# A change to a kernel

A Trainium2 kernel in Tile for eight cores. Each change is traced through the code before it is run; then its result is given, and at the end why.

## The inputs

From the reference program:

~~~python
kernel_name = 'mk_seq_preln_d1_jaxref_r8_30e4da'
_drawn_inputs = setup_float32
def setup_float32(seed: int=0):
    np.random.seed(seed)
    _w = jnp.asarray
    def _L0_attn_setup():
        import math
        import jax, jax.numpy as jnp
        import numpy as np
        N_EMBD = 128
        N_HEAD = 16
        HEAD_DIM = N_EMBD // N_HEAD
        key = jax.random.key(0)
        k1, k2, k3, k4, k5 = jax.random.split(key, 5)
        B, T, C = (1, 512, N_EMBD)
        s = 1.0 / math.sqrt(C)
        return {'x': jax.random.normal(k1, (B, T, C), dtype=jnp.float32), 'w_qkv': jax.random.normal(k2, (C, 3 * C), dtype=jnp.float32) * s, 'b_qkv': jnp.zeros((3 * C,), dtype=jnp.float32), 'w_proj': jax.random.normal(k3, (C, C), dtype=jnp.float32) * s, 'b_proj': jnp.zeros((C,), dtype=jnp.float32)}
    _L0_attn_in = _L0_attn_setup()
    def _L0_ffn_setup():
        import jax, jax.numpy as jnp
        import numpy as np
        B, S, D, H, E = (4, 256, 128, 512, 8)
        THRESHOLD = 0.5
        key = jax.random.key(0)
        ks = jax.random.split(key, 7)
        s_in = 1.0 / np.sqrt(D)
        s_h = 1.0 / np.sqrt(H)
        return {'x': jax.random.normal(ks[0], (B, S, D), dtype=jnp.float32), 'Wg': jax.random.uniform(ks[1], (D, E), jnp.float32, -s_in, s_in), 'bg': jax.random.uniform(ks[2], (E,), jnp.float32, -s_in, s_in), 'W1': jax.random.uniform(ks[3], (E, D, H), jnp.float32, -s_in, s_in), 'b1': jax.random.uniform(ks[4], (E, H), jnp.float32, -s_in, s_in), 'W2': jax.random.uniform(ks[5], (E, H, D), jnp.float32, -s_h, s_h), 'b2': jax.random.uniform(ks[6], (E, D), jnp.float32, -s_h, s_h)}
    _L0_ffn_in = _L0_ffn_setup()
    _d = {'L0_attn_x': _L0_attn_in['x'], 'L0_attn_w_qkv': _L0_attn_in['w_qkv'], 'L0_attn_b_qkv': _L0_attn_in['b_qkv'], 'L0_attn_w_proj': _L0_attn_in['w_proj'], 'L0_attn_b_proj': _L0_attn_in['b_proj'], 'L0_ffn_Wg': _L0_ffn_in['Wg'], 'L0_ffn_bg': _L0_ffn_in['bg'], 'L0_ffn_W1': _L0_ffn_in['W1'], 'L0_ffn_b1': _L0_ffn_in['b1'], 'L0_ffn_W2': _L0_ffn_in['W2'], 'L0_ffn_b2': _L0_ffn_in['b2']}
    _x0 = _d['L0_attn_x']
    _d['L0_attn_x'] = jax.random.normal(jax.random.fold_in(jax.random.key(0), 1), (8, 512, 128), dtype=_x0.dtype)
    del _x0
    return _d
def setup_float32(seed=0):
    import zlib
    import numpy as np
    out = dict(_drawn_inputs(seed))
    spreads = {'L0_attn_b_qkv': (0.0, 0.1), 'L0_attn_b_proj': (0.0, 0.1)}
    factors = {}
    for name, (base, spread) in spreads.items():
        noise = np.random.default_rng([zlib.crc32(name.encode()), seed]).standard_normal(out[name].shape)
        drawn = base * np.exp(spread * noise) if base else spread * noise
        out[name] = jnp.asarray(drawn.astype(out[name].dtype))
    for name, factor in factors.items():
        out[name] = (out[name] * factor).astype(out[name].dtype)
    return out
def setup_inputs():
    return {k: jnp.asarray(v).astype(jnp.bfloat16) for k, v in setup_float32(0).items()}
~~~

## The kernel

This version passes the check below.

~~~python
import concourse.bass as bass
import concourse.tile as tile
from concourse import mybir
FP32 = mybir.dt.float32
BF16 = mybir.dt.bfloat16
U32 = mybir.dt.uint32
ALU = mybir.AluOpType
ACT = mybir.ActivationFunctionType
ENG = mybir.EngineType
GROUPS = [list(range(8))]
EPS = 1e-5
SCALE = 8.0 ** -0.5
def input_shard_spec():
    return {"L0_attn_x": (("core_a", "core_b", "hbm"), None, None)}
def kernel(tc, ins, outs):
    nc = tc.nc
    out = outs[0][:, :, :]
    x_in = ins["L0_attn_x"][0, :, :]
    w_qkv = ins["L0_attn_w_qkv"]
    b_qkv = ins["L0_attn_b_qkv"][:]
    w_proj = ins["L0_attn_w_proj"]
    b_proj = ins["L0_attn_b_proj"][:]
    Wg, bg = ins["L0_ffn_Wg"][:, :], ins["L0_ffn_bg"][:]
    W1, b1 = ins["L0_ffn_W1"][:, :, :], ins["L0_ffn_b1"][:, :]
    W2, b2 = ins["L0_ffn_W2"][:, :, :], ins["L0_ffn_b2"][:, :]
    with (
        tc.sbuf_pool(name="const", bufs=1) as cp,
        tc.psum_pool(name="ps", bufs=1) as pp,
        tc.manual_schedule(engines={ENG.PE, ENG.Activation, ENG.DVE, ENG.Pool, ENG.SP}),
    ):
        V_, G_, A_, P_ = nc.vector, nc.gpsimd, nc.scalar, nc.tensor
        xs = cp.tile([128, 4, 128], BF16, name="xs")
        wr = cp.tile([128, 384], BF16, name="wr")
        rb = cp.tile([128, 384], BF16, name="rb")
        bpb = cp.tile([128, 128], BF16, name="bpb")
        wproj = cp.tile([128, 128], BF16, name="wproj")
        wg = cp.tile([128, 8], BF16, name="wg")
        wg0 = cp.tile([128, 8], BF16, name="wg0")
        w1r = cp.tile([128, 8, 512], BF16, name="w1r")
        rb1 = cp.tile([128, 8, 512], BF16, name="rb1")
        w2 = cp.tile([128, 8, 4, 128], BF16, name="w2")
        b2s = cp.tile([8, 128], BF16, name="b2s")
        zt = cp.tile([8, 512], BF16, name="zt")
        mhalf = cp.tile([128, 4], FP32, name="mhalf")
        dummy = cp.tile([128, 1], FP32, name="dummy")
        ident = cp.tile([128, 128], BF16, name="ident")
        wq = cp.tile([128, 4, 4, 32], BF16, name="wq")
        wk = cp.tile([128, 4, 4, 32], BF16, name="wk")
        wv = cp.tile([128, 16, 9], BF16, name="wv")
        w1 = cp.tile([128, 8, 512], BF16, name="w1")
        xn = cp.tile([128, 4, 128], BF16, name="xn")
        xb = cp.tile([128, 4, 128], FP32, name="xb")
        xnT = [cp.tile([128, 128], BF16, name=f"xnT{b}") for b in range(4)]
        qT = [cp.tile([128, 4, 128], BF16, name=f"qT{b}") for b in range(4)]
        kT = [cp.tile([128, 4, 128], BF16, name=f"kT{b}") for b in range(4)]
        V = [cp.tile([128, 16, 9], BF16, name=f"V{b}") for b in range(4)]
        PT = {(qb, kb): cp.tile([128, 4, 4, 128], BF16, name=f"P{qb}{kb}") for qb in range(4) for kb in range(qb + 1)}
        at = [cp.tile([128, 16, 8], BF16, name=f"at{b}") for b in range(4)]
        x1s = [cp.tile([128, 128], FP32, name=f"x1s{b}") for b in range(4)]
        xn2 = [cp.tile([128, 128], BF16, name=f"xn2{b}") for b in range(4)]
        xT = [cp.tile([128, 128], BF16, name=f"xT{b}") for b in range(4)]
        wt = [cp.tile([128, 8], BF16, name=f"wt{b}") for b in range(4)]
        wT = [cp.tile([8, 128], BF16, name=f"wT{b}") for b in range(4)]
        wB = [cp.tile([128, 8, 128], BF16, name=f"wB{b}") for b in range(4)]
        mine = cp.tile([128, 4, 128], BF16, name="mine")
        xv = x_in.rearrange("(b p) c -> p b c", p=128)
        W1v = W1.rearrange("e d h -> d e h")
        W2v = W2.rearrange("e (p c) d -> p e c d", c=4)
        sy = nc.sync
        sy.dma_start(out=xs[:, 0:1], in_=xv[:, 0:1])
        A_.dma_start(out=wr[1:128], in_=w_qkv[1:128, :])
        sy.dma_start(out=rb[1:128], in_=w_qkv[0:1, :].to_broadcast([127, 384]))
        A_.dma_start(out=wr[0:1], in_=b_qkv.unsqueeze(0))
        sy.dma_start(out=xs[:, 1:4], in_=xv[:, 1:4])
        sy.dma_start(out=bpb[:], in_=b_proj.unsqueeze(0).to_broadcast([128, 128]))
        sy.dma_start(out=wproj[:], in_=w_proj[:, :])
        sy.dma_start(out=w1r[0:1], in_=b1.unsqueeze(0))
        sy.dma_start(out=w1r[1:128, 0:4], in_=W1v[1:128, 0:4])
        sy.dma_start(out=rb1[1:128, 0:4], in_=W1v[0:1, 0:4].to_broadcast([127, 4, 512]))
        sy.dma_start(out=wg[1:128], in_=Wg[1:128, :])
        sy.dma_start(out=wg[0:1], in_=bg.unsqueeze(0))
        sy.dma_start(out=wg0[:], in_=Wg[0:1, :].to_broadcast([128, 8]))
        V_.memset(zt[:].bitcast(U32), 0)
        sy.dma_start(out=rb1[0:1], in_=zt[:])
        sy.dma_start(out=w2[:, 0:4], in_=W2v[:, 0:4])
        sy.dma_start(out=w1r[1:128, 4:8], in_=W1v[1:128, 4:8])
        sy.dma_start(out=rb1[1:128, 4:8], in_=W1v[0:1, 4:8].to_broadcast([127, 4, 512]))
        sy.dma_start(out=b2s[:], in_=b2[:, :])
        sy.dma_start(out=w2[:, 4:8], in_=W2v[:, 4:8])
        V_.memset(wq[:].bitcast(U32), 0)
        V_.memset(wk[:].bitcast(U32), 0)
        V_.memset(wv[:], 0.0)
        V_.memset(wv[0:1, :, 8:9], 1.0)
        V_.memset(rb[0:1].bitcast(U32), 0)
        G_.memset(mhalf[:], -0.5)
        A_.activation(out=dummy[:], in_=mhalf[:, 0:1], func=ACT.Exp)
        G_.memset(ident[:], 0.0)
        G_.affine_select(out=ident[:], in_=ident[:], compare_op=ALU.not_equal, fill=1.0,
                         base=0, pattern=[[-1, 128]], channel_multiplier=1)
        G_.memset(xn[:, :, 0:1], 1.0)
        class Sched:
            LAT = {"PE": {"PE": 0.0, "ACT": 0.19, "DVE": 0.19, "Pool": 0.2},
                   "ACT": {"PE": 0.17, "ACT": 0.13, "DVE": 0.16, "Pool": 0.18},
                   "DVE": {"PE": 0.17, "ACT": 0.17, "DVE": 0.13, "Pool": 0.17},
                   "Pool": {"PE": 0.17, "ACT": 0.17, "DVE": 0.1, "Pool": 0.1}}
            def __init__(self):
                self.ops = {}
                self.banks = {"S": 1, "h": 2, "y": 1, "m": 1}
            def add(self, name, eng, dur, deps, fn, take=None, give=None, at=0.0, prio=0.0, mode=0):
                assert name not in self.ops, name
                self.ops[name] = dict(name=name, eng=eng, dur=dur, deps=deps, fn=fn, take=take, give=give, at=at, prio=prio, mode=mode)
            def run(self, free):
                ops = self.ops
                rank = {}
                users = {n: [] for n in ops}
                for n, o in ops.items():
                    for d in o["deps"]:
                        users[d].append(n)
                def height(n):
                    if n not in rank:
                        o = ops[n]
                        rank[n] = o["dur"] + max([self.LAT[o["eng"]][ops[u]["eng"]] + height(u) for u in users[n]], default=0.0)
                    return rank[n]
                for n in ops:
                    height(n)
                end, order, left = {}, [], dict(ops)
                slots = {t: [0.0] * k for t, k in self.banks.items()}
                held = {}
                mode = 0
                while left:
                    best = None
                    for n, o in left.items():
                        if any(d not in end for d in o["deps"]):
                            continue
                        if o["take"] and not slots[o["take"][0]]:
                            continue
                        t = max([free[o["eng"]], o["at"]] + [end[d] + self.LAT[ops[d]["eng"]][o["eng"]] for d in o["deps"]])
                        if o["take"]:
                            t = max(t, min(slots[o["take"][0]]))
                        if o["eng"] == "PE" and o["mode"] != mode:
                            t += 0.1
                        key = (round(t, 3), -(rank[n] + o["prio"]), n)
                        if best is None or key < best[0]:
                            best = (key, n, t)
                    assert best, ("stuck", list(left))
                    _, n, t = best
                    o = left.pop(n)
                    e = t + o["dur"]
                    end[n] = e
                    free[o["eng"]] = e
                    if o["eng"] == "PE":
                        mode = o["mode"]
                    if o["take"]:
                        tag, key = o["take"]
                        slots[tag].remove(min(slots[tag]))
                        held[tag, key] = True
                    if o["give"]:
                        held.pop(o["give"])
                        slots[o["give"][0]].append(e + 0.17)
                    order.append((t, n))
                self.order, self.end = order, end
                return [ops[n]["fn"] for _, n in sorted(order, key=lambda z: z[0])]
        s = Sched()
        add = s.add
        T = {}
        def tile_ps(key, shape, dt, tag, bufs=1):
            T[key] = pp.tile(shape, dt, name=key[0], tag=tag, bufs=bufs)
            return T[key]
        def tile_sb(key, shape, dt):
            T[key] = cp.tile(shape, dt, name="_".join(map(str, key)))
            return T[key]
        COL = 0.066
        COLD = 0.107
        st = cp.tile([128, 4, 6], FP32, name="st")
        mv = cp.tile([128, 4, 2], FP32, name="mv")
        rs1 = cp.tile([128, 4], FP32, name="rs1")
        def wview(t, lo):
            return t[:, lo:lo + 128].rearrange("p (g i d) -> p g i d", g=4, i=4)
        def vview(t):
            return t[:, 256:384].rearrange("p (h d) -> p h d", d=8)
        WARR, X0, X1 = 3.6, 2.2, 4.0
        add("wq", "DVE", 0.135, [], lambda: V_.tensor_tensor(out=wq[:, :, :, 0:8], in0=wview(wr, 0), in1=wview(rb, 0), op=ALU.subtract), at=WARR, prio=50)
        add("wk", "DVE", 0.135, [], lambda: V_.tensor_tensor(out=wk[:, :, :, 0:8], in0=wview(wr, 128), in1=wview(rb, 128), op=ALU.subtract), at=WARR, prio=49)
        add("wv", "DVE", 0.135, [], lambda: V_.tensor_tensor(out=wv[:, :, 0:8], in0=vview(wr), in1=vview(rb), op=ALU.subtract), at=WARR)
        add("xb", "Pool", 1.1, [], lambda: G_.tensor_tensor(out=xb[:], in0=xs[:], in1=bpb[:].unsqueeze(1).to_broadcast([128, 4, 128]), op=ALU.add), at=8.0)
        def rstd(rs, var):
            G_.tensor_scalar(out=rs, in0=var, scalar1=EPS, scalar2=None, op0=ALU.add)
            G_.tensor_tensor(out=rs, in0=rs, in1=mhalf[:, 0:rs.shape[-1]], op=ALU.pow)
        def ln1(bs, at):
            def stats(b):
                return lambda: V_.bn_stats(out=st[:, b], in_=xs[:, b])
            def aggr(b):
                return lambda: V_.bn_aggr(out=mv[:, b], in_=st[:, b])
            for b in bs:
                add(f"bn{b}", "DVE", 0.2, [], stats(b), at=at)
                add(f"ag{b}", "DVE", 0.075, [f"bn{b}"], aggr(b))
            lo, hi = bs[0], bs[-1] + 1
            add(f"rs{lo}", "Pool", 0.8, [f"ag{b}" for b in bs],
                lambda: rstd(rs1[:, lo:hi], mv[:, lo:hi, 1:2].rearrange("p b o -> p (b o)")))
        ln1([0], X0)
        ln1([1, 2, 3], X1)
        def qkv(b):
            c = 0.107
            src = f"rs{min(b, 1)}"
            add(f"nm{b}", "DVE", 0.22, [src], lambda: V_.tensor_scalar(
                out=xn[:, b, 1:128], in0=xs[:, b, 1:128], scalar1=mv[:, b, 0:1], scalar2=rs1[:, b:b + 1], op0=ALU.subtract, op1=ALU.mult))
            add(f"t{b}", "PE", c, [f"nm{b}"], lambda: P_.transpose(tile_ps(("pt", b), [128, 128], BF16, "m")[:], xn[:, b], ident[:]), take=("m", f"t{b}"))
            if b == 0:
                add(f"xt{b}", "ACT", 0.158, [f"t{b}"], lambda: A_.copy(out=xnT[b][:], in_=T["pt", b][:]), give=("m", f"t{b}"))
            else:
                add(f"xt{b}", "DVE", 0.131, [f"t{b}"], lambda: V_.tensor_copy(out=xnT[b][:], in_=T["pt", b][:]), give=("m", f"t{b}"))
            def mm(w, key):
                def go():
                    p = tile_ps((key, b), [128, 4, 128], FP32, "h", 2)
                    for g in range(4):
                        P_.matmul(p[:, g], w[:, g].rearrange("p i r -> p (i r)"), xnT[b][:], start=True, stop=True)
                return go
            add(f"q{b}", "PE", 4 * c, [f"xt{b}", "wq"], mm(wq, "pq"), take=("h", f"q{b}"))
            add(f"k{b}", "PE", 4 * c, [f"xt{b}", "wk"], mm(wk, "pk"), take=("h", f"k{b}"))
            add(f"qe{b}", "DVE", 0.6, [f"q{b}"], lambda: V_.tensor_copy(out=qT[b][:], in_=T["pq", b][:]), give=("h", f"q{b}"))
            if b in (0, 3):
                add(f"ke{b}", "ACT", 0.48, [f"k{b}"], lambda: A_.copy(out=kT[b][:], in_=T["pk", b][:]), give=("h", f"k{b}"))
            else:
                add(f"ke{b}", "DVE", 0.6, [f"k{b}"], lambda: V_.tensor_copy(out=kT[b][:], in_=T["pk", b][:]), give=("h", f"k{b}"))
            add(f"v{b}", "PE", 0.12, [f"xt{b}", "wv"], lambda: P_.matmul(
                tile_ps(("pv", b), [128, 144], FP32, "y")[:], xnT[b][:], wv[:].rearrange("p h d -> p (h d)"), start=True, stop=True), take=("y", f"v{b}"))
            add(f"ve{b}", "DVE", 0.215, [f"v{b}"], lambda: V_.tensor_copy(
                out=V[b][:].rearrange("p h d -> p (h d)"), in_=T["pv", b][:]), give=("y", f"v{b}"))
        for b in range(4):
            qkv(b)
        def attn(qb, kb):
            u = f"{qb}{kb}"
            P = PT[qb, kb]
            def mm():
                S = tile_ps(("S", qb, kb), [128, 4, 4, 128], FP32, "S")
                for g in range(4):
                    for i in range(4):
                        P_.matmul(S[:, i, g], kT[kb][32 * i:32 * i + 32, g], qT[qb][32 * i:32 * i + 32, g], start=True, stop=True)
            def ex(i):
                return lambda: A_.activation(out=P[:, i:i + 2], in_=T["S", qb, kb][:, i:i + 2], func=ACT.Exp, scale=SCALE)
            def mask(i):
                return lambda: G_.affine_select(out=P[:, i:i + 2], in_=P[:, i:i + 2], compare_op=ALU.is_ge, fill=0.0, base=0,
                                                pattern=[[0, 8], [1, 128]], channel_multiplier=-1)
            prev = f"{qb}{kb + 1}" if kb < qb else (f"{qb - 1}0" if qb else None)
            add("s" + u, "PE", 0.35, [f"qe{qb}", f"ke{kb}"] + (["eb" + prev] if prev else []), mm, take=("S", u), mode=1)
            add("ea" + u, "ACT", 0.904, ["s" + u], ex(0))
            add("eb" + u, "ACT", 0.904, ["s" + u, "ea" + u], ex(2), give=("S", u))
            if kb == qb:
                add("ma" + u, "Pool", 1.033, ["ea" + u], mask(0))
                add("mb" + u, "Pool", 1.033, ["eb" + u], mask(2))
        def pvs(qb):
            kbs = list(range(qb, -1, -1))
            parts = [kbs] if qb == 0 else [kbs[:-1], kbs[-1:]]
            def go(part, first, last):
                def f():
                    po = tile_ps(("po", qb), [128, 16, 9], FP32, "m") if first else T["po", qb]
                    for n, kb in enumerate(part):
                        for i in range(4):
                            for g in range(4):
                                h = 4 * g + i
                                P_.matmul(po[:, h], PT[qb, kb][:, i, g], V[kb][:, h], start=(first and n == 0 and i == 0 and g == 0),
                                          stop=(last and kb == 0), skip_group_check=True)
                return f
            for k, part in enumerate(parts):
                deps = [f"ve{kb}" for kb in part] + [f"eb{qb}{kb}" for kb in part]
                if qb in part:
                    deps += [f"ma{qb}{qb}", f"mb{qb}{qb}"]
                if k == 0 and qb:
                    deps.append(f"z{qb - 1}")
                if k == 1:
                    deps.append(f"pv{qb}0")
                add(f"pv{qb}{k}", "PE", 0.43 * len(part), deps, go(part, k == 0, k == len(parts) - 1),
                    take=("m", f"o{qb}") if k == 0 else None)
            add(f"rec{qb}", "DVE", 0.165, [f"pv{qb}{len(parts) - 1}"], lambda: V_.reciprocal(
                tile_sb(("rec", qb), [128, 16, 1], FP32)[:], T["po", qb][:, :, 8:9]))
            add(f"at{qb}", "DVE", 0.2, [f"rec{qb}"], lambda: V_.tensor_tensor(
                out=at[qb][:], in0=T["po", qb][:, :, 0:8], in1=T["rec", qb][:].to_broadcast([128, 16, 8]), op=ALU.mult), give=("m", f"o{qb}"))
        def prologue(qb):
            add(f"ta{qb}", "PE", COL, [f"at{qb}"], lambda: P_.transpose(
                tile_ps(("pa", qb), [128, 128], BF16, "m")[:], at[qb][:].rearrange("p h d -> p (h d)"), ident[:]), take=("m", f"ta{qb}"))
            add(f"ate{qb}", "DVE", 0.131, [f"ta{qb}"], lambda: V_.tensor_copy(
                out=tile_sb(("aT", qb), [128, 128], BF16)[:], in_=T["pa", qb][:]), give=("m", f"ta{qb}"))
            add(f"pj{qb}", "PE", COL, [f"ate{qb}"], lambda: P_.matmul(
                tile_ps(("pj", qb), [128, 128], FP32, "m")[:], T["aT", qb][:], wproj[:], start=True, stop=True), take=("m", f"pj{qb}"))
            add(f"x1{qb}", "DVE", 0.2, [f"pj{qb}", "xb"], lambda: V_.tensor_tensor(
                out=x1s[qb][:], in0=T["pj", qb][:], in1=xb[:, qb], op=ALU.add), give=("m", f"pj{qb}"))
            add(f"bs{qb}", "DVE", 0.2, [f"x1{qb}"], lambda: V_.bn_stats(out=tile_sb(("st2", qb), [128, 6], FP32)[:], in_=x1s[qb][:]))
            add(f"ba{qb}", "DVE", 0.075, [f"bs{qb}"], lambda: V_.bn_aggr(out=tile_sb(("mv2", qb), [128, 2], FP32)[:], in_=T["st2", qb][:]))
            add(f"rs2{qb}", "Pool", 0.78, [f"ba{qb}"], lambda: rstd(tile_sb(("rs2", qb), [128, 1], FP32)[:], T["mv2", qb][:, 1:2]), prio=20)
            add(f"c0{qb}", "Pool", 0.34, [f"rs2{qb}"], lambda: G_.tensor_scalar(
                out=tile_sb(("c0", qb), [128, 1], FP32)[:], in0=x1s[qb][:, 0:1], scalar1=T["mv2", qb][:, 0:1], scalar2=T["rs2", qb][:],
                op0=ALU.subtract, op1=ALU.mult))
            add(f"n2{qb}", "DVE", 0.256, [f"rs2{qb}"], lambda: V_.tensor_scalar(
                out=xn2[qb][:, 1:128], in0=x1s[qb][:, 1:128], scalar1=T["mv2", qb][:, 0:1], scalar2=T["rs2", qb][:], op0=ALU.subtract, op1=ALU.mult))
            add(f"tb{qb}", "PE", COL, [f"n2{qb}"], lambda: P_.transpose(
                tile_ps(("px", qb), [128, 128], BF16, "m")[:], xn2[qb][:], ident[:]), take=("m", f"tb{qb}"))
            add(f"xT{qb}", "DVE", 0.131, [f"tb{qb}"], lambda: V_.tensor_copy(out=xT[qb][:], in_=T["px", qb][:]), give=("m", f"tb{qb}"))
            add(f"pg{qb}", "PE", 0.02, [f"xT{qb}"], lambda: P_.matmul(
                tile_ps(("pg", qb), [128, 8], FP32, "m")[:], xT[qb][:], wg[:], start=True, stop=True), take=("m", f"pg{qb}"))
            add(f"z{qb}", "DVE", 0.138, [f"pg{qb}", f"c0{qb}"], lambda: V_.scalar_tensor_tensor(
                out=tile_sb(("z", qb), [128, 8], FP32)[:], in0=wg0[:], scalar=T["c0", qb][:], in1=T["pg", qb][:], op0=ALU.mult, op1=ALU.add),
                give=("m", f"pg{qb}"))
            add(f"th{qb}", "ACT", 0.1, [f"z{qb}"], lambda: A_.activation(
                out=tile_sb(("th", qb), [128, 8], FP32)[:], in_=T["z", qb][:], func=ACT.Tanh, scale=0.5), prio=20)
            add(f"pr{qb}", "DVE", 0.07, [f"th{qb}"], lambda: V_.tensor_scalar(
                out=tile_sb(("pr", qb), [128, 8], FP32)[:], in0=T["th", qb][:], scalar1=0.5, scalar2=0.5, op0=ALU.mult, op1=ALU.add))
            add(f"wt{qb}", "DVE", 0.08, [f"pr{qb}"], lambda: V_.scalar_tensor_tensor(
                out=wt[qb][:], in0=T["pr", qb][:], scalar=0.5, in1=T["pr", qb][:], op0=ALU.is_gt, op1=ALU.mult))
            for half in range(2):
                def bc(half=half):
                    p = tile_ps(("pw", qb, half), [128, 4, 128], FP32, "h", 2)
                    for j in range(4):
                        e = 4 * half + j
                        P_.matmul(p[:, j], wt[qb][:, e:e + 1].to_broadcast([128, 128]), ident[:], start=True, stop=True)
                add(f"wb{qb}{half}", "PE", 4 * COL, [f"wt{qb}"], bc, take=("h", f"wb{qb}{half}"))
                eng = "ACT" if half == 0 else "DVE"
                def ev(half=half, eng=eng):
                    o = wB[qb][:, 4 * half:4 * half + 4]
                    if eng == "ACT":
                        A_.copy(out=o, in_=T["pw", qb, half][:])
                    else:
                        V_.tensor_copy(out=o, in_=T["pw", qb, half][:])
                add(f"wbe{qb}{half}", eng, 0.48 if eng == "ACT" else 0.6, [f"wb{qb}{half}"], ev, give=("h", f"wb{qb}{half}"), prio=10 - half)
            add(f"tw{qb}", "PE", COL, [f"wt{qb}"], lambda: P_.transpose(
                tile_ps(("pwt", qb), [8, 128], BF16, "y")[:], wt[qb][:], ident[:]), take=("y", f"tw{qb}"))
            add(f"wT{qb}", "DVE", 0.131, [f"tw{qb}"], lambda: V_.tensor_copy(out=wT[qb][:], in_=T["pwt", qb][:]), give=("y", f"tw{qb}"))
        def prep_w1(e, eng, at):
            E = {"DVE": V_, "Pool": G_}[eng]
            add(f"w1{e}", eng, 0.335 if eng == "DVE" else 1.1, [], lambda: E.tensor_tensor(
                out=w1[:, e], in0=w1r[:, e], in1=rb1[:, e], op=ALU.subtract), at=at, prio=-100 if eng == "Pool" else -3)
        for e in range(8):
            prep_w1(e, "Pool" if e % 2 else "DVE", 9.0 if e < 4 else 13.5)
        def ffn(qb):
            on_act = ON_ACT[qb]
            add(f"yi{qb}", "PE", COL, [f"wT{qb}"], lambda: P_.matmul(
                tile_ps(("y", qb), [128, 128], FP32, "y")[:], wT[qb][:], b2s[:], start=True, stop=False, skip_group_check=True), take=("y", f"y{qb}"))
            for e in range(8):
                u = f"{qb}{e}"
                half = e // 4
                act = e in on_act
                if act:
                    add("xw" + u, "Pool", 0.38, [f"xT{qb}", f"wbe{qb}{half}"], lambda e=e: G_.tensor_tensor(
                        out=tile_sb(("xw", qb, e), [128, 128], BF16)[:], in0=xT[qb][:], in1=wB[qb][:, e], op=ALU.mult))
                def h(e=e, act=act):
                    hp = tile_ps(("hp", qb, e), [128, 4, 128], FP32, "h", 2)
                    src = T["xw", qb, e] if act else xT[qb]
                    for c in range(4):
                        P_.matmul(hp[:, c], w1[:, e].rearrange("p (j c) -> p c j", c=4)[:, c], src[:], start=True, stop=True)
                add("h" + u, "PE", 4 * COL, ["xw" + u if act else f"wbe{qb}{half}", f"w1{e}"], h, take=("h", u))
                def r(e=e, act=act):
                    hT = tile_sb(("hT", qb, e), [128, 4, 128], BF16)
                    if act:
                        A_.activation(out=hT[:], in_=T["hp", qb, e][:], func=ACT.Relu)
                    else:
                        V_.scalar_tensor_tensor(out=hT[:], in0=T["hp", qb, e][:], scalar=0.0,
                                                in1=wB[qb][:, e:e + 1].to_broadcast([128, 4, 128]), op0=ALU.max, op1=ALU.mult)
                add("r" + u, "ACT" if act else "DVE", 0.48 if act else 0.6, ["h" + u] + ([] if act else [f"wbe{qb}{half}"]), r, give=("h", u))
                def y(e=e):
                    for c in range(4):
                        P_.matmul(T["y", qb][:], T["hT", qb, e][:, c], w2[:, e, c], start=False, stop=(e == 7 and c == 3), skip_group_check=True)
                add("y" + u, "PE", 4 * COL, ["r" + u] + ([f"y{qb}{e - 1}"] if e else [f"yi{qb}"]), y)
            add(f"out{qb}", "DVE", 0.2, [f"y{qb}7"], lambda: V_.tensor_tensor(
                out=mine[:, qb], in0=T["y", qb][:], in1=x1s[qb][:], op=ALU.add), give=("y", f"y{qb}"))
        ON_ACT = [(3, 6), (0, 3, 6), (0, 2, 4, 6), (0, 2, 4, 6)]
        for qb in range(4):
            for kb in range(qb, -1, -1):
                attn(qb, kb)
            pvs(qb)
            prologue(qb)
            ffn(qb)
        for b in range(4):
            G_.memset(xn2[b][:, 0:1], 1.0)
        program = s.run({"PE": 0.0, "ACT": 3.6, "DVE": 2.0, "Pool": 2.6})
        for fn in program:
            fn()
        every = cp.tile([128, 8, 512], BF16, name="every")
        with tc.collective(replica_groups=GROUPS, shared_outs=[every[:]], sems=1) as cc:
            (recv,) = cc.sems
            inc = cc.remote_dma_broadcast_einops(every[:], mine[:].rearrange("p b c -> p (b c)"), remote_sem=recv,
                                                 repeat="R p f -> S p R f")
            cc.wait_inc(recv, inc, acquire=[every[:]])
        ov = out.rearrange("r (b p) c -> p r b c", p=128)
        for r in range(8):
            nc.sync.dma_start(out=ov[:, r], in_=every[:, r].rearrange("p (b c) -> p b c", b=4))
~~~

## The check

Each version is built for the chip and then run in the instruction-level simulator with its race detector on. The run must end, and the outputs must be finite and agree with the reference within bounds. A version can fail by a data race, a semaphore race, a deadlock, NaN or inf, wrong values, a read of memory that it has not written, or a refusal by the build. The simulator fills memory that was never written with NaN and refuses most reads of bytes that still belong to an earlier tile. Tile gives a tile its slot at its first write; tiles of one tag take their slots in the order in which the code first writes them, while other ready work may be reordered; a deadlock over slots is found when the kernel is built.

## Change 1, to the kernel above

~~~diff
--- before.py
+++ after.py
@@ -98,6 +98,9 @@
         G_.affine_select(out=ident[:], in_=ident[:], compare_op=ALU.not_equal, fill=1.0,
                          base=0, pattern=[[-1, 128]], channel_multiplier=1)
         G_.memset(xn[:, :, 0:1], 1.0)
+        tri = cp.tile([128, 128], BF16, name="tri")
+        G_.memset(tri[:], 1.0)
+        G_.affine_select(out=tri[:], in_=tri[:], compare_op=ALU.is_ge, fill=0.0, base=0, pattern=[[1, 128]], channel_multiplier=-1)
         class Sched:
             LAT = {"PE": {"PE": 0.0, "ACT": 0.19, "DVE": 0.19, "Pool": 0.2},
                    "ACT": {"PE": 0.17, "ACT": 0.13, "DVE": 0.16, "Pool": 0.18},
@@ -106,9 +109,9 @@
             def __init__(self):
                 self.ops = {}
                 self.banks = {"S": 1, "h": 2, "y": 1, "m": 1}
-            def add(self, name, eng, dur, deps, fn, take=None, give=None, at=0.0, prio=0.0, mode=0):
+            def add(self, name, eng, dur, deps, fn, take=None, give=None, at=0.0, prio=0.0, mode=0, rank=None):
                 assert name not in self.ops, name
-                self.ops[name] = dict(name=name, eng=eng, dur=dur, deps=deps, fn=fn, take=take, give=give, at=at, prio=prio, mode=mode)
+                self.ops[name] = dict(name=name, eng=eng, dur=dur, deps=deps, fn=fn, take=take, give=give, at=at, prio=prio, mode=mode, rank=rank)
             def run(self, free):
                 ops = self.ops
                 rank = {}
@@ -123,12 +126,15 @@
                     return rank[n]
                 for n in ops:
                     height(n)
+                for n, o in ops.items():
+                    if o["rank"] is not None:
+                        rank[n] = o["rank"]
                 end, order, left = {}, [], dict(ops)
                 slots = {t: [0.0] * k for t, k in self.banks.items()}
                 held = {}
                 mode = 0
                 while left:
-                    best = None
+                    cand = []
                     for n, o in left.items():
                         if any(d not in end for d in o["deps"]):
                             continue
@@ -137,14 +143,14 @@
                         t = max([free[o["eng"]], o["at"]] + [end[d] + self.LAT[ops[d]["eng"]][o["eng"]] for d in o["deps"]])
                         if o["take"]:
                             t = max(t, min(slots[o["take"][0]]))
-                        if o["eng"] == "PE" and o["mode"] != mode:
-                            t += 0.1
-                        key = (round(t, 3), -(rank[n] + o["prio"]), n)
-                        if best is None or key < best[0]:
-                            best = (key, n, t)
-                    assert best, ("stuck", list(left))
-                    _, n, t = best
+                        cand.append((t, -(rank[n] + o["prio"]), n))
+                    assert cand, ("stuck", list(left))
+                    t0, _, n0 = min(cand)
+                    eng = ops[n0]["eng"]
+                    _, _, n, t = min((r, t, n, t) for t, r, n in cand if ops[n]["eng"] == eng and t <= t0 + SLACK[eng])
                     o = left.pop(n)
+                    if eng == "PE" and o["mode"] != mode:
+                        t += 0.1
                     e = t + o["dur"]
                     end[n] = e
                     free[o["eng"]] = e
@@ -160,6 +166,9 @@
                     order.append((t, n))
                 self.order, self.end = order, end
                 return [ops[n]["fn"] for _, n in sorted(order, key=lambda z: z[0])]
+        PRM = dict(FR0=23.39, FR1=0.98, RR=3.57, YR=58.59, SPE=0.06, SACT=0.84, SDVE=0.14, SPOOL=0.68, PB=[6.8, 6.3, 0.3, -8.6], WB=[11.6, 18.5, 27.8, 11.3], ON=[(0, 6, 7), (0, 1, 2, 3, 4, 5, 6, 7), (0, 1, 3, 4, 5, 6, 7), (0, 1, 3, 4, 5)], W1P=19.11, W1E='PDDPDPPD', KE='AADA', WBE='AAADDDDD', XB=6.3)
+        FR0, FR1, RR, YR = PRM["FR0"], PRM["FR1"], PRM["RR"], PRM["YR"]
+        SLACK = {"PE": PRM["SPE"], "ACT": PRM["SACT"], "DVE": PRM["SDVE"], "Pool": PRM["SPOOL"]}
         s = Sched()
         add = s.add
         T = {}
@@ -182,7 +191,7 @@
         add("wq", "DVE", 0.135, [], lambda: V_.tensor_tensor(out=wq[:, :, :, 0:8], in0=wview(wr, 0), in1=wview(rb, 0), op=ALU.subtract), at=WARR, prio=50)
         add("wk", "DVE", 0.135, [], lambda: V_.tensor_tensor(out=wk[:, :, :, 0:8], in0=wview(wr, 128), in1=wview(rb, 128), op=ALU.subtract), at=WARR, prio=49)
         add("wv", "DVE", 0.135, [], lambda: V_.tensor_tensor(out=wv[:, :, 0:8], in0=vview(wr), in1=vview(rb), op=ALU.subtract), at=WARR)
-        add("xb", "Pool", 1.1, [], lambda: G_.tensor_tensor(out=xb[:], in0=xs[:], in1=bpb[:].unsqueeze(1).to_broadcast([128, 4, 128]), op=ALU.add), at=8.0)
+        add("xb", "Pool", 1.1, [], lambda: G_.tensor_tensor(out=xb[:], in0=xs[:], in1=bpb[:].unsqueeze(1).to_broadcast([128, 4, 128]), op=ALU.add), at=PRM["XB"])
         def rstd(rs, var):
             G_.tensor_scalar(out=rs, in0=var, scalar1=EPS, scalar2=None, op0=ALU.add)
             G_.tensor_tensor(out=rs, in0=rs, in1=mhalf[:, 0:rs.shape[-1]], op=ALU.pow)
@@ -218,7 +227,7 @@
             add(f"q{b}", "PE", 4 * c, [f"xt{b}", "wq"], mm(wq, "pq"), take=("h", f"q{b}"))
             add(f"k{b}", "PE", 4 * c, [f"xt{b}", "wk"], mm(wk, "pk"), take=("h", f"k{b}"))
             add(f"qe{b}", "DVE", 0.6, [f"q{b}"], lambda: V_.tensor_copy(out=qT[b][:], in_=T["pq", b][:]), give=("h", f"q{b}"))
-            if b in (0, 3):
+            if PRM["KE"][b] == "A":
                 add(f"ke{b}", "ACT", 0.48, [f"k{b}"], lambda: A_.copy(out=kT[b][:], in_=T["pk", b][:]), give=("h", f"k{b}"))
             else:
                 add(f"ke{b}", "DVE", 0.6, [f"k{b}"], lambda: V_.tensor_copy(out=kT[b][:], in_=T["pk", b][:]), give=("h", f"k{b}"))
@@ -243,14 +252,19 @@
                                                 pattern=[[0, 8], [1, 128]], channel_multiplier=-1)
             prev = f"{qb}{kb + 1}" if kb < qb else (f"{qb - 1}0" if qb else None)
             add("s" + u, "PE", 0.35, [f"qe{qb}", f"ke{kb}"] + (["eb" + prev] if prev else []), mm, take=("S", u), mode=1)
-            add("ea" + u, "ACT", 0.904, ["s" + u], ex(0))
-            add("eb" + u, "ACT", 0.904, ["s" + u, "ea" + u], ex(2), give=("S", u))
+            add("ea" + u, "ACT", 0.904, ["s" + u], ex(0), prio=1)
+            add("eb" + u, "ACT", 0.904, ["s" + u], ex(2), give=("S", u))
             if kb == qb:
                 add("ma" + u, "Pool", 1.033, ["ea" + u], mask(0))
-                add("mb" + u, "Pool", 1.033, ["eb" + u], mask(2))
+                if qb == 0:
+                    add("mb" + u, "DVE", 0.6, ["eb" + u], lambda: V_.tensor_tensor(
+                        out=P[:, 2:4].rearrange("p i g t -> p (i g) t"), in0=P[:, 2:4].rearrange("p i g t -> p (i g) t"),
+                        in1=tri[:].unsqueeze(1).to_broadcast([128, 8, 128]), op=ALU.mult), prio=5)
+                else:
+                    add("mb" + u, "Pool", 1.033, ["eb" + u], mask(2))
         def pvs(qb):
             kbs = list(range(qb, -1, -1))
-            parts = [kbs] if qb == 0 else [kbs[:-1], kbs[-1:]]
+            parts = [[kb] for kb in kbs]
             def go(part, first, last):
                 def f():
                     po = tile_ps(("po", qb), [128, 16, 9], FP32, "m") if first else T["po", qb]
@@ -267,8 +281,8 @@
                     deps += [f"ma{qb}{qb}", f"mb{qb}{qb}"]
                 if k == 0 and qb:
                     deps.append(f"z{qb - 1}")
-                if k == 1:
-                    deps.append(f"pv{qb}0")
+                if k:
+                    deps.append(f"pv{qb}{k - 1}")
                 add(f"pv{qb}{k}", "PE", 0.43 * len(part), deps, go(part, k == 0, k == len(parts) - 1),
                     take=("m", f"o{qb}") if k == 0 else None)
             add(f"rec{qb}", "DVE", 0.165, [f"pv{qb}{len(parts) - 1}"], lambda: V_.reciprocal(
@@ -276,6 +290,9 @@
             add(f"at{qb}", "DVE", 0.2, [f"rec{qb}"], lambda: V_.tensor_tensor(
                 out=at[qb][:], in0=T["po", qb][:, :, 0:8], in1=T["rec", qb][:].to_broadcast([128, 16, 8]), op=ALU.mult), give=("m", f"o{qb}"))
         def prologue(qb):
+            def add(name, *a, **k):
+                k["prio"] = k.get("prio", 0) + PRM["WB" if name[:2] in ("wb", "pr", "wt", "th", "tw", "wT") else "PB"][qb]
+                s.add(name, *a, **k)
             add(f"ta{qb}", "PE", COL, [f"at{qb}"], lambda: P_.transpose(
                 tile_ps(("pa", qb), [128, 128], BF16, "m")[:], at[qb][:].rearrange("p h d -> p (h d)"), ident[:]), take=("m", f"ta{qb}"))
             add(f"ate{qb}", "DVE", 0.131, [f"ta{qb}"], lambda: V_.tensor_copy(
@@ -313,7 +330,7 @@
                         e = 4 * half + j
                         P_.matmul(p[:, j], wt[qb][:, e:e + 1].to_broadcast([128, 128]), ident[:], start=True, stop=True)
                 add(f"wb{qb}{half}", "PE", 4 * COL, [f"wt{qb}"], bc, take=("h", f"wb{qb}{half}"))
-                eng = "ACT" if half == 0 else "DVE"
+                eng = "ACT" if PRM["WBE"][2 * qb + half] == "A" else "DVE"
                 def ev(half=half, eng=eng):
                     o = wB[qb][:, 4 * half:4 * half + 4]
                     if eng == "ACT":
@@ -327,26 +344,27 @@
         def prep_w1(e, eng, at):
             E = {"DVE": V_, "Pool": G_}[eng]
             add(f"w1{e}", eng, 0.335 if eng == "DVE" else 1.1, [], lambda: E.tensor_tensor(
-                out=w1[:, e], in0=w1r[:, e], in1=rb1[:, e], op=ALU.subtract), at=at, prio=-100 if eng == "Pool" else -3)
+                out=w1[:, e], in0=w1r[:, e], in1=rb1[:, e], op=ALU.subtract), at=at, prio=PRM["W1P"])
         for e in range(8):
-            prep_w1(e, "Pool" if e % 2 else "DVE", 9.0 if e < 4 else 13.5)
+            prep_w1(e, "DVE" if PRM["W1E"][e] == "D" else "Pool", 9.0 if e < 4 else 13.5)
         def ffn(qb):
             on_act = ON_ACT[qb]
             add(f"yi{qb}", "PE", COL, [f"wT{qb}"], lambda: P_.matmul(
-                tile_ps(("y", qb), [128, 128], FP32, "y")[:], wT[qb][:], b2s[:], start=True, stop=False, skip_group_check=True), take=("y", f"y{qb}"))
+                tile_ps(("y", qb), [128, 128], FP32, "y")[:], wT[qb][:], b2s[:], start=True, stop=False, skip_group_check=True), take=("y", f"y{qb}"), rank=FR0 - FR1 * 8 * qb)
             for e in range(8):
                 u = f"{qb}{e}"
                 half = e // 4
+                hr = FR0 - FR1 * (8 * qb + e)
                 act = e in on_act
                 if act:
                     add("xw" + u, "Pool", 0.38, [f"xT{qb}", f"wbe{qb}{half}"], lambda e=e: G_.tensor_tensor(
-                        out=tile_sb(("xw", qb, e), [128, 128], BF16)[:], in0=xT[qb][:], in1=wB[qb][:, e], op=ALU.mult))
+                        out=tile_sb(("xw", qb, e), [128, 128], BF16)[:], in0=xT[qb][:], in1=wB[qb][:, e], op=ALU.mult), rank=hr + 1)
                 def h(e=e, act=act):
                     hp = tile_ps(("hp", qb, e), [128, 4, 128], FP32, "h", 2)
                     src = T["xw", qb, e] if act else xT[qb]
                     for c in range(4):
                         P_.matmul(hp[:, c], w1[:, e].rearrange("p (j c) -> p c j", c=4)[:, c], src[:], start=True, stop=True)
-                add("h" + u, "PE", 4 * COL, ["xw" + u if act else f"wbe{qb}{half}", f"w1{e}"], h, take=("h", u))
+                add("h" + u, "PE", 4 * COL, ["xw" + u if act else f"wbe{qb}{half}", f"w1{e}"], h, take=("h", u), rank=hr)
                 def r(e=e, act=act):
                     hT = tile_sb(("hT", qb, e), [128, 4, 128], BF16)
                     if act:
@@ -354,14 +372,14 @@
                     else:
                         V_.scalar_tensor_tensor(out=hT[:], in0=T["hp", qb, e][:], scalar=0.0,
                                                 in1=wB[qb][:, e:e + 1].to_broadcast([128, 4, 128]), op0=ALU.max, op1=ALU.mult)
-                add("r" + u, "ACT" if act else "DVE", 0.48 if act else 0.6, ["h" + u] + ([] if act else [f"wbe{qb}{half}"]), r, give=("h", u))
+                add("r" + u, "ACT" if act else "DVE", 0.48 if act else 0.6, ["h" + u] + ([] if act else [f"wbe{qb}{half}"]), r, give=("h", u), rank=hr + RR)
                 def y(e=e):
                     for c in range(4):
                         P_.matmul(T["y", qb][:], T["hT", qb, e][:, c], w2[:, e, c], start=False, stop=(e == 7 and c == 3), skip_group_check=True)
-                add("y" + u, "PE", 4 * COL, ["r" + u] + ([f"y{qb}{e - 1}"] if e else [f"yi{qb}"]), y)
+                add("y" + u, "PE", 4 * COL, ["r" + u] + ([f"y{qb}{e - 1}"] if e else [f"yi{qb}"]), y, rank=hr - YR)
             add(f"out{qb}", "DVE", 0.2, [f"y{qb}7"], lambda: V_.tensor_tensor(
-                out=mine[:, qb], in0=T["y", qb][:], in1=x1s[qb][:], op=ALU.add), give=("y", f"y{qb}"))
-        ON_ACT = [(3, 6), (0, 3, 6), (0, 2, 4, 6), (0, 2, 4, 6)]
+                out=mine[:, qb], in0=T["y", qb][:], in1=x1s[qb][:], op=ALU.add), give=("y", f"y{qb}"), rank=100)
+        ON_ACT = PRM["ON"]
         for qb in range(4):
             for kb in range(qb, -1, -1):
                 attn(qb, kb)
~~~

### Trace

1. The hunks in order.
 - `tri`: new [128,128] BF16 tile, two Pool instructions.
 - `add` takes `rank`; `run` overrides heights and selects among candidates within `SLACK`; the PE mode penalty moves after selection.
 - `PRM`, `FR0`, `SLACK` constants; `xb` start 6.3; `ke` engine by `KE`.
 - `eb` loses its dependency on `ea`; `mb00` moves to DVE with `tri`.
 - `pvs` splits into one part per `kb`.
 - `prologue` gets a local `add` with priority offsets; `wbe` engines by `WBE`.
 - `prep_w1` engines by `W1E`; ffn ranks; `ON_ACT` from `PRM["ON"]`.

2. `tri`: memset 1.0, then `affine_select(... compare_op=ALU.is_ge, fill=0.0, base=0, pattern=[[1, 128]], channel_multiplier=-1)`. The predicate is t - p >= 0, so tri[p,t] is 1 for t >= p. The Pool mask uses pattern `[[0, 8], [1, 128]]` with the same multiplier, hence the same predicate per group. P has key positions on partitions and queries on the free axis, so causal. Both write before `program` runs. The size is 256 bytes per partition. Closed.

3. `mb00` on DVE: `P[:, 2:4]` is [128,2,4,128], rearranged `p i g t -> p (i g) t` to [128,8,128]; i has step 512 and g step 128, so merging is uniform. `in1` broadcasts tri to [128,8,128] with step 0. All SBUF, BF16, start partition 0, in place with equal addressing. `tensor_tensor` has only 1x and 2x_1P modes, so no split halves overlap. Values are exp outputs, finite, so multiplying by 0 gives 0. Does it run before eb00? Its dependency names eb00, and Tile tracks the read after write. Closed.

4. `eb` without `ea`. `S` has [128,4,4,128] FP32 = 8192 bytes, four banks. `eb` holds `give=("S", u)`. May `eb` be emitted before `ea`, giving the slot back while `ea` still reads? In the model, the next `s` depends on `eb` + prev only. `ea` has prio 1, but its rank must also be considered: ea's users are only `ma` for diagonals; pv deps name `eb`, and `ma` when diagonal. For off-diagonal units, pv depends on `eb{qb}{kb}` only, and `ea` has no users, so height 0.904, while `eb` has a large height. So `eb` goes first and `ea` may be delayed long. What does program order then say?

5. Consequence: pv for off-diagonal kb reads `PT[qb, kb][:, i, g]` for i in 0..3. i = 0,1 are written by `ea`. If `ea10` is emitted after `pv1x`, the matmul reads PT10[:,0:2] before any write: NaN memory. Does anything tie `ea` before pv? pv deps: `[f"ve{kb}"...] + [f"eb{qb}{kb}"...]`, plus ma/mb for the diagonal. Previously `eb` depended on `ea`, so it was transitive. Now it is not. A further constraint is the S tile: the next S tile's first write waits for release of the earlier tile, and so for an `ea` emitted after that too. So program order decides.

6. Order under the new selector, for ACT. Candidates on ACT within SACT 0.84 of the earliest t0 are compared by `-(rank+prio)`. After `s10` ends, both `ea10` and `eb10` are ready at the same t. Rank of `ea10`: 0.904 + 1 = 1.904. Rank of `eb10`: 0.904 plus the height of `pv1x` or of `s21`/`s22` onward, tens of µs. So `eb10` is picked at that moment. Diagonal `ea11`: its user `ma11` on Pool 1.033 leads to pv10, so its height exceeds or compares with `eb11`, and prio 1 helps; no fault there needs following.

7. After `eb10` (at t, end t+0.904), candidates on ACT: `ea10` at t+0.904 with 1.904; others: `r`, `ke`, `th`, `wbe`. Next `s22` needs `eb10` (+0.19 or 0.17), 0.35 long, plus mode and latency 0.19, so `ea22`/`eb22` become candidates about 0.7 to 0.8 after eb10 ends. A candidate's t must be at most t0 + 0.84, with t0 the earliest, `ea10` at free[ACT]. The selector iterates: min(cand) picks n0 globally by time, so `s22` on PE at t+0.904+0.17 is considered after `ea10` at t+0.904 with smaller t, unless other ACT work of higher rank is taken. If no other ACT candidate lies within slack, n0 = `ea10` and it is taken at t+0.904. With other ready ACT work such as `r`, `wbe` or `ke3` within 0.84, that is chosen first, and `ea10` slips.

8. Does slippage arise? `ea10` slips only while better ACT ops stand. For S release: Tile's tile S(1,0) is released after all its accessors, including `ea10` traced later. If `s22` is emitted before `ea10`, then S(2,2) first write waits for a release that depends on `ea10`, which stands later in ACT order. ACT order has `ea10` before `ea22` or not; PE waits on ACT's `ea10`, which needs only `s10`. If nothing on ACT before `ea10` needs PE work after `s22`, it proceeds; otherwise a cycle forms. ACT `r` ops need PE `h` ops.

9. How often? Off-diagonals number six: 10, 21, 20, 32, 31, 30. The ranks: `r` has hr + 3.57 with hr = 23.39 - 0.98(8qb+e): for qb=0, about 27 to 20; for qb=3, e=5: 23.39-28.42+3.57 = -1.46. So `r` of qb 0 and 1 (e up to 7: 23.39-14.7+3.57 = 12.3) beats 1.904, and qb=2 up to e about 7 gives 23.39-22.54+3.57 = 4.4. `ON[0]` is (0,6,7) and `ON[1]` all eight, so ACT has many `r` ops that outrank off-diagonal `ea`. The next units' `eb22`, `ea22` too outrank it once ready within 0.84.

10. Starvation: once `eb10` is done, `s22` is emitted if PE time comes first; then `eb22` ready outranks `ea10`. In the model nothing holds slot S for `ea10`. Then three ways to fail exist: pv reads P10[:,0:2] unwritten; S slot cycle; or order benign when ACT idles. Early on (qb 1, around `s10`), ACT work is `ke2`/`ke3`, `th0`, `wbe00`; `ke2` and `ke3` are high rank. For units 32, 31, 30 `r` ops of qb 0, 1, 2 abound, so delay there is quite likely.

11. Which comes first? `tile_ps` gives S bufs=1. Trace order `s22` writing before a late read by `ea10`: first write of the new tile waits for the release of the old one, whose last accessor is `ea10`, later in program order. Under `manual_schedule` the engines' order is that of the code. For PE: `s22` waits for `ea10`; ACT: `ea10` stands behind `r` or `eb22`. If `eb22` precedes `ea10` on ACT, `eb22` needs `s22`: a cycle, found at build. If only `r` precedes, it resolves unless the `h` sits after `s22`. Missing-write pv otherwise is an unwritten read.

12. Remaining places. `pvs` parts: start only at the first part's n=0,i=0,g=0; chained; one bank 576 bytes; `T["po"]` made first. qb=0 one part. `W1E`, `WBE` and `KE` engines are legal: Pool touches only SBUF. `ON` of qb=1 makes all xw on Pool, SBUF. `y` ranks: yi holds tag "y" order by `give`. `tw` and `v` share "y"; take/give serialises. Local `add` in prologue: `prio` default handled. `SLACK` exists before `s.run`. These close.

13. Weighing: the dropped `ea` dependency leaves P[:,0:2] of off-diagonal blocks unordered before pv in the emitted list, and S reuse before its read. The ranks in steps 6 and 9 push `ea` last, so a fault is probable. An S-slot cycle at build precedes any unwritten read at run, because `eb` of the next unit outranks the stranded `ea`. The forecast is a deadlock found when the kernel is built, with an unwritten read as the second possibility.

Verdict before the run: it deadlocks (chance of passing: 26 in 100).

### Result

The version deadlocked.

~~~text
concourse.bass_interp.DeadlockException: Deadlock detected!
Tile S_511 (needed by I-512, InstMatmult from kernel.py::247) is waiting for a slot of tag 'S' (without tag= or offset=, a tile's tag is its name) of pool 'ps' (bufs=1); all of that tag's slots are held by S_440.
If the tiles on a line above must be live at the same time, raise bufs= for their tag or give some of them another tag.
Core 0, ins I-513, InstMatmult from kernel.py::247 deadlocked waiting for instruction I-512, InstMatmult from kernel.py::247 to start in instruction I-513
Core 0, ins I-514, InstMatmult from kernel.py::247 deadlocked waiting for instruction I-512, InstMatmult from kernel.py::247 to start in instruction I-514
Core 0, ins I-516, InstMatmult from kernel.py::247 deadlocked waiting for instruction I-513, InstMatmult from kernels/tile_own_3
~~~

## Trying a fix

Step 11 found this: S_511 waits, through I-512, for the one 'S' slot (bufs=1) held by S_440, likely because its `ea` stands behind the next `eb`. Both the next `s` and `pv` must wait for `ea`; those two places leave `eb` independent of it.

~~~diff
--- before.py
+++ after.py
@@ -252,5 +252,5 @@
                                                 pattern=[[0, 8], [1, 128]], channel_multiplier=-1)
             prev = f"{qb}{kb + 1}" if kb < qb else (f"{qb - 1}0" if qb else None)
-            add("s" + u, "PE", 0.35, [f"qe{qb}", f"ke{kb}"] + (["eb" + prev] if prev else []), mm, take=("S", u), mode=1)
+            add("s" + u, "PE", 0.35, [f"qe{qb}", f"ke{kb}"] + (["ea" + prev, "eb" + prev] if prev else []), mm, take=("S", u), mode=1)
             add("ea" + u, "ACT", 0.904, ["s" + u], ex(0), prio=1)
             add("eb" + u, "ACT", 0.904, ["s" + u], ex(2), give=("S", u))
@@ -277,5 +277,5 @@
                 return f
             for k, part in enumerate(parts):
-                deps = [f"ve{kb}" for kb in part] + [f"eb{qb}{kb}" for kb in part]
+                deps = [f"ve{kb}" for kb in part] + [f"ea{qb}{kb}" for kb in part] + [f"eb{qb}{kb}" for kb in part]
                 if qb in part:
                     deps += [f"ma{qb}{qb}", f"mb{qb}{qb}"]
~~~

Every reader of an S tile is now emitted before the next `s`, and both halves of each P block before their `pv`. The new edges point only from `ea` to later work, so they add no cycle, and they take no memory. The other PSUM tags already give their slot at the last reader. The remaining risk is a second fault in the reordered list or in the new `tri` mask that the deadlock hid; by the code neither shows one. Chance of passing: 90 in 100.

The patched version passed the check.

The run confirms that these two edges are enough for the check (it was not run on a chip). The patch cures the fault, and gives up no legal overlap: both consumers need what `ea` reads or writes. It also raises the height of `ea`, so prio 1 places it before its `eb` in each unit. That the next `eb` closed the cycle remains a guess at left-out lines. The two edges were not tested apart.

## Why change 1 failed

The deciding rule comes from the message and the code: one slot of S is held until every reader of its tile is done, whichever operation carries `give` in the scheduler's own model. Under `manual_schedule` the engines keep the emitted order, so a reader left behind work that needs the next tile never runs. Before the change, `["s" + u, "ea" + u]` on `eb` put both readers before the next `s`.

On a chip. The build stops while the instructions are being ordered, so no program exists and nothing reaches a chip.

The trace in hindsight. The decision came in steps 4, 8 and 11: `eb` returns S while `ea` is unplaced, and one slot turns that into a cycle. Step 6 holds for `ea11`: it and `eb11` both lead through a 1.033 Pool mask to `pv10`, the way of `eb11` through `s10` is shorter, and prio 1 breaks the tie. It does not carry to the later diagonals: `eb22` also reaches `pv22` through `s21` and `s20`, which puts its height at least 1.155 above that of `ea22`, more than prio 1 covers. Step 10 wrongly counts `ke2` as ACT work: `KE='AADA'` puts it on DVE. Which unit stalls, left open in step 10, is not settled by the message. The unwritten read of P[:,0:2] in step 5 was not reached; the patched version lacks it, since each `pv` part now names its own `ea`.

To carry over. When a hand-written scheduler loses an edge between two readers of one PSUM tile, check that no reader is left, in the kept order of its engine, behind work that needs the tile that takes the slot next, and that consumers naming only one of them still follow the other's writes. Placing the next tile's first write after every reader is the simple way to ensure the first.
